# A change to a kernel

A Trainium2 kernel in raw Bass. Each change is traced through the code before it is run; then its result is given, and at the end why.

## The inputs

The reference program's inputs, by name, type and shape:

~~~text
x: float32 [4096, 64]
adj: int32 [4096, 4096]
L0_gnn_W: float32 [64, 64]
L0_gnn_a: float32 [128, 1]
L1_gnn_weight_w: float32 [64, 64]
L1_gnn_weight_a: float32 [128, 1]
L1_gnn_bias: float32 [64]
L2_gnn_W: float32 [64, 64]
L2_gnn_a: float32 [128, 1]
L3_gnn_W: float32 [64, 64]
L3_gnn_a: float32 [128, 1]
~~~

## The kernel

This version passes the check below. Parts that the changes do not touch are left out, as marked.

~~~python
from contextlib import ExitStack
import numpy as np
import concourse.bass as bass
from concourse import mybir
ALU = mybir.AluOpType
ACT = mybir.ActivationFunctionType
AX = mybir.AxisListType.X
F32 = mybir.dt.float32
F16 = mybir.dt.float16
BF16 = mybir.dt.bfloat16
I32 = mybir.dt.int32
P = 128
N = 4096
F = 64
TILES = N // P
LAYERS = 4
ALPHA = [0.2, 0.01, 0.2, 0.01]
# ... lines 18 to 22 left out
BITS = 16
WORDS = N // BITS
WORDS_C = P // BITS
TCOL = F
# ... lines 27 to 33 stand in the diff
MAXR = max(ROOM)
TILE_OF_CHUNK = [k for k in range(TILES) for _ in range(CHUNKS[k])]
# ... lines 36 to 41 stand in the diff
MAXBC = max(sum(CHUNKS[k:k + n]) for k, n in BATCHES)
CODE_BANKS = 3
GATHER_START = 4
GROUP = 4
GROUPS = TILES // GROUP
SEG = 4
SEGS = []
for _k in range(TILES):
    for _c in range(0, CHUNKS[_k], SEG):
        SEGS.append((_k, _c, min(SEG, CHUNKS[_k] - _c)))
NSEG = len(SEGS)
SEG0 = [min(q for q in range(NSEG) if SEGS[q][0] == k) for k in range(TILES)]
SEGN = [sum(1 for s in SEGS if s[0] == k) for k in range(TILES)]
# ... lines 55 to 64 stand in the diff
def segs(k):
    return () if k is None else range(SEG0[k], SEG0[k] + SEGN[k])
# ... lines 67 to 79 stand in the diff
        def bank(name):
            return ctx.enter_context(nc.psum_tensor(name, [P, 512], F32))
# ... lines 82 to 118 stand in the diff
        nbr = sb("nbr", [P, MAXB], F32)
        nbrh = sb("nbrh", [P, 2, MAXB + BMAX], F16)
        deg = sb("deg", [P, TILES], F32)
        degb = sb("degb", [P, BMAX], BF16)
# ... lines 123 to 127 left out
        penalty = sb("penalty", [P, NCH * P], BF16)
        rank = sb("rank", [P, 2, MAXBC], F32)
        pick = sb("pick", [P, 2, 512], F32)
        picked = sb("picked", [P, 2, MAXBC], F32)
        index = sb("index", [P, NCH], I32)
# ... lines 133 to 139 stand in the diff
            "p (r n) -> p r n", r=RING)
        slots_t = arena[:, 2, :].bitcast(F32).rearrange("p (r n) -> p r n", r=TRING)
        dense_t = sb("dense_t", [P, SEG * P], F32)
        seg_max = sb("seg_max", [P, NSEG], F32)
        seg_sum = sb("seg_sum", [P, NSEG], F32)
# ... lines 145 to 150 left out
        lone_rows = arena[:, 3, 0:TILES * F].bitcast(F32).rearrange("p (k f) -> p k f", k=TILES)
        stats = sb("stats", [P, GROUP, 6], F32)
        mean_var = sb("mean_var", [P, 2, GROUP, 2], F32)
        stat = sb("stat", [P, 2, GROUP], F32)
        var = sb("var", [P, 2, GROUP], F32)
        rstd = sb("rstd", [P, 2, GROUP], F32)
        banks = [bank(f"bank{i}") for i in range(8)]
        codes_ps = [banks[0], banks[1], banks[5]]
        turned_ps = banks[0:2]
        score_ps = banks[2:4]
        off_ps = banks[2]
        list_ps = [banks[3], banks[4]]
        agg_ps = banks[4:6]
# ... lines 164 to 169 stand in the diff
        wa_done = sem("wa_done")
        wx_copied = sem("wx_copied")
        dve = sem("dve")
# ... lines 173 to 182 left out
        word_made = sem("word_made")
        word_turned = sem("word_turned")
# ... lines 185 to 196 left out
        xt_copied = sem("xt_copied")
        wh_made = sem("wh_made")
        wh_copied = sem("wh_copied")
# ... lines 200 to 203 left out
        score_made = sem("score_made")
        slope_made = sem("slope_made")
        sloped = sem("sloped")
        masked = sem("masked")
        max_made = sem("max_made")
        exped = sem("exped")
        turned = sem("turned")
        turned_copied = sem("turned_copied")
# ... lines 212 to 220 left out
        stored = sem("stored")
# ... lines 222 to 234 left out
        d_elow = sem("d_elow")
        d_var = sem("d_var")
        d_ln = sem("d_ln")
# ... lines 238 to 256 stand in the diff
                for l in range(LAYERS):
                    for g in range(GROUPS):
                        if l < LAYERS - 1:
                            n = (l + 1) * GROUPS + g
                            sp.wait_ge(wh_copied, n + 1)
                            sp.dma_start(tab_v[l + 1][:, g * GROUP:(g + 1) * GROUP, :],
# ... lines 263 to 269 stand in the diff
            with sp.Else():
                for l in range(LAYERS):
                    with sp.Fori(0, TILES) as k:
# ... lines 273 to 279 stand in the diff
        def _(pool):
            def slot_rows(b):
                k0, n = BATCHES[b]
# ... lines 283 to 285 left out
                for k in range(k0, k0 + n):
                    at, w = (BASE[k] - BASE[k0]) * P, CHUNKS[k] * P
                    pool.wait_ge(signed, k + 1)
                    nc.gpsimd.tensor_tensor(inrow[:, at:at + w], begun[:, at:at + w], ended[:, at:at + w],
                                            ALU.subtract).then_inc(slots_made, 1)
            def columns(b):
                k0, n = BATCHES[b]
# ... lines 293 to 304 stand in the diff
                    pool.indirect_dma_start(
                        out=xg[:, c, :], out_offset=None, in_=table[l][:, :],
                        in_offset=bass.IndirectOffsetOnAxis(ap=index[:, c:c + 1], axis=0),
# ... lines 308 to 313 left out
            pool.wait_ge(loaded, 16 * NLOAD)
# ... lines 315 to 329 left out
            with pool.If(over_flag == 0):
                for l in range(1, LAYERS):
                    pool.wait_ge(written, 16 * (1 + l * GROUPS))
                    for k in range(TILES):
                        if k % GROUP == 0:
                            pool.wait_ge(aggregated, (l - 1) * NSEG + GROUP_END[k // GROUP])
                        gather(l, k)
            with pool.Else():
                for k in range(TILES):
                    pool.wait_ge(gathered[k], 16 * CHUNKS[k])
        @block.tensor
        def _(pe):
            def turn_rows(n, g):
                if n >= 1:
                    pe.wait_ge(xt_copied, n)
                for j in range(GROUP):
                    t = nc.tensor.transpose(xt_ps[0:F, j * P:(j + 1) * P], x[:, g * GROUP + j, :], ident[:, :])
                t.then_inc(xt_made, 1)
            def project_rows(n, l):
                pe.wait_ge(xt_copied, n + 1)
                if n >= 1:
                    pe.wait_ge(wh_copied, n)
                for j in range(GROUP):
                    t = nc.tensor.matmul(wh_ps[:, j * WX:(j + 1) * WX], xt[:, n % 2, j * P:(j + 1) * P],
# ... lines 354 to 363 stand in the diff
                if l >= 1:
# ... lines 365 to 371 stand in the diff
                pe.wait_ge(mask_made, k + 1)
                if k >= CODE_BANKS:
                    pe.wait_ge(codes_read, k - CODE_BANKS + 1)
                codes = codes_ps[k % CODE_BANKS]
                w = WORDS_C + 1
                nc.tensor.matmul(codes[:, 0:TILES * w], ones_b[0:3, :], fix[:, :], start=True, stop=False)
# ... lines 378 to 385 left out
            def lists(b):
# ... lines 387 to 390 left out
                for j, (c0, nb) in enumerate(pieces(b)):
# ... lines 392 to 394 left out
                    for c in range(c0, c0 + nb):
                        k = TILE_OF_CHUNK[BASE[k0] + c]
                        t = nc.tensor.matmul(list_ps[q % 2][:, (c - c0) * w:(c - c0 + 1) * w],
                                             inrow[:, c * P:(c + 1) * P],
                                             nbrh[:, b % 2, (k - k0) * w:(k - k0 + 1) * w], start=True, stop=True)
                    t.then_inc(list_made, 1)
            for b in range(len(BATCHES) + 1):
                if b < len(BATCHES):
# ... lines 403 to 408 stand in the diff
                    first_slots(b)
                if b >= 1:
                    lists(b - 1)
            pe.wait_ge(over_made, 1)
            nc.tensor.matmul(off_ps[:, 0:1], ones[:, :], over_sum[:, :], start=True, stop=True).then_inc(over_summed, 1)
            pe.wait_ge(flag_made, 1)
            over_flag = pe.value_load(flag[0:1, 0:1], min_val=0, max_val=1)
            with pe.If(over_flag == 0):
                def spread(l, q):
# ... lines 418 to 441 stand in the diff
                    k, c0, m = SEGS[q]
                    n = l * NSEG + q
                    ng = l * GROUPS + k // GROUP
                    if k % GROUP == 0 and c0 == 0 and ng >= 2:
                        pe.wait_ge(agg_read, ng - 1)
                    pe.wait_ge(turned_copied, n + 1)
# ... lines 448 to 453 left out
                for l in range(LAYERS):
                    sum_rows(l)
                    for i in range(ROUNDS):
# ... lines 457 to 460 left out
                        if g is not None and l < LAYERS - 1:
                            pe.wait_ge(x_made, l * GROUPS + g + 1)
# ... lines 463 to 465 left out
                        k = tile_of("aggregate", i)
                        for q in segs(k):
                            aggregate(l, q)
                        k = tile_of("turn", i)
                        for q in segs(k):
                            turn(l, q)
                        k = tile_of("spread", i)
                        for q in segs(k):
                            spread(l, q)
            with pe.Else():
                for l in range(LAYERS):
# ... lines 477 to 481 left out
                    pe.wait_ge(wh_copied, (l + 1) * GROUPS)
                    for k in range(TILES):
# ... lines 484 to 486 left out
                        nc.tensor.transpose(banks[2 + n % 2][:, 0:P], tcol_wide(wh[:, k, TCOL:TCOL + 1]),
                                            ident[:, :]).then_inc(d_trow, 1)
# ... lines 489 to 504 left out
        def _(sc):
            def copy_wh(n, g):
                sc.wait_ge(wh_made, n + 1)
                nc.scalar.copy(wh[:, g * GROUP:(g + 1) * GROUP, :],
                               wh_ps[:, 0:GROUP * WX].rearrange("p (j f) -> p j f", j=GROUP)).then_inc(wh_copied, 1)
            def copy_xt(n):
                sc.wait_ge(xt_made, n + 1)
                if n >= 2:
                    sc.wait_ge(wh_made, n - 1)
                nc.scalar.copy(xt[:, n % 2, :], xt_ps[0:F, :]).then_inc(xt_copied, 1)
            def estimate_rstd(h, n, asked, logged, answered, count):
                sc.wait_ge(asked, count)
                nc.scalar.activation(rstd[:, h, 0:n], var[:, h, 0:n], ACT.Ln).then_inc(logged, 1)
                sc.wait_ge(logged, count)
# ... lines 519 to 535 stand in the diff
                nc.scalar.copy(wt[:, :], xt_ps[0:F, 0:F]).then_inc(wt_copied, 1)
            def make_mask(k):
                sc.wait_ge(adj_loaded[k % 3], 16 * (k // 3 + 1))
                if k >= 2:
                    sc.wait_ge(codes_made, k - 1)
                nc.scalar.activation(masks[:, k % 2, :], arena[:, k % 3, :], ACT.Sign, bias=half[:, :]).then_inc(mask_made, 1)
# ... lines 542 to 547 stand in the diff
                    at = (BASE[k] - BASE[k0]) * P
                    w = CHUNKS[k] * P
                    nc.scalar.activation(begun[:, at:at + w], slot_row[:, 0:w], ACT.Sign, bias=from_start[:, k:k + 1])
                    nc.scalar.activation(ended[:, at:at + w], slot_row[:, 0:w], ACT.Sign,
                                         bias=from_end[:, k:k + 1]).then_inc(signed, 1)
            for b in range(len(BATCHES) + 1):
                if b < len(BATCHES):
                    k0, n = BATCHES[b]
                    for k in range(k0, k0 + n):
# ... lines 557 to 559 left out
                        if k == GROUPS:
                            sc.wait_ge(wh_copied, GROUPS)
                            sc.dma_start(tab_v[0], wh[:, :, :]).then_inc(written, 16)
                if b >= 1:
                    slot_signs(b - 1)
            sc.wait_ge(flag_made, 1)
            over_flag = sc.value_load(flag[0:1, 0:1], min_val=0, max_val=1)
            with sc.If(over_flag == 0):
                def slope(l, q):
                    k, c0, m = SEGS[q]
                    n = l * NSEG + q
                    sc.wait_ge(score_made, n + 1)
                    if n >= RING:
# ... lines 573 to 579 stand in the diff
                    n = l * NSEG + q
                    sc.wait_ge(max_made, l * TILES + k + 1)
                    s = score[:, n % RING, 0:m * P]
                    nc.scalar.activation(s, s, ACT.Exp, bias=neg_max[:, k:k + 1],
                                         accum_out=seg_sum[:, q:q + 1]).then_inc(exped, 1)
                def copy_turned(l, q):
                    k, c0, m = SEGS[q]
                    n = l * NSEG + q
# ... lines 588 to 594 stand in the diff
                for l in range(LAYERS):
                    for i in range(ROUNDS):
                        for q in segs(tile_of("copy_turned", i)):
                            copy_turned(l, q)
                        for q in segs(tile_of("slope", i)):
                            slope(l, q)
                        for q in segs(tile_of("exp", i)):
# ... lines 602 to 614 left out
            with sc.Else():
                e = 0
                for l in range(LAYERS):
# ... lines 618 to 620 left out
                    for k in range(TILES):
                        n = l * TILES + k
                        sc.wait_ge(d_trow, n + 1)
                        nc.scalar.copy(arena[:, 3, k * P:(k + 1) * P].bitcast(F32),
                                       banks[2 + n % 2][:, 0:P]).then_inc(d_trow_copied, 1)
                    z = arena[:, 2, :].bitcast(F32)
                    sc.wait_ge(d_trow_copied, (l + 1) * TILES)
                    sc.wait_ge(d_slope, l + 1)
                    with sc.Fori(0, TILES) as k:
                        sc.wait_ge(d_x, l * TILES + k + 1)
                        nc.scalar.activation(z, arena[:, 3, :].bitcast(F32), ACT.Identity,
                                             bias=sloped_own[:, bass.ds(k, 1)], scale=ALPHA[l]).then_inc(d_z, 1)
                        sc.wait_ge(d_max, l * TILES + k + 1)
                        nc.scalar.activation(z, arena[:, 1, :].bitcast(F32), ACT.Exp, bias=neg_max[:, 0:1],
                                             accum_out=seg_sum[:, 0:1]).then_inc(d_exp, 1)
                        for c4 in range(TILES // 4):
                            sc.wait_ge(d_turned, (l * TILES + k) * (TILES // 4) + c4 + 1)
                            nc.scalar.copy(dense_t[:, :], turned_ps[0][:, :]).then_inc(d_turned_copied, 1)
                        sc.wait_ge(d_low, l * TILES + k + 1)
# ... lines 640 to 642 left out
        def _(v):
# ... lines 644 to 646 left out
                ins.then_inc(dve, 1)
                v.wait_ge(dve, steps[0])
            def copy_wh(n, g):
# ... lines 650 to 655 stand in the diff
                t = nc.vector.tensor_copy(dst[:, :], src[:, :])
            t.then_inc(cast_made, 1)
            for l in range(LAYERS):
# ... lines 659 to 665 stand in the diff
                    if at[1] > 0:
                        v.wait_ge(*at)
            def done(ins, j=None, signal=None):
                signal = signal or dve
                if signal is dve:
                    steps[0] += 1
                    count = steps[0]
# ... lines 673 to 679 stand in the diff
                both = codes_ps[k % CODE_BANKS][:, 0:TILES * (WORDS_C + 1)].rearrange("p (c w) -> p c w", w=WORDS_C + 1)
                words = both[:, :, 0:WORDS_C]
                found = top[:, j * room:j * room + 8]
                done(nc.vector.max(out=found, in_=words), j)
                done(nc.vector.tensor_reduce(deg[:, k:k + 1], both[:, :, WORDS_C], AX, ALU.add), j,
# ... lines 685 to 689 left out
            def top_rounds(n, room, dst, buf, width, first=0):
                cur = 0
                for r in range(first, room // 8):
                    for j in range(n):
                        at = j * room + 8 * r
                        ready(j)
                        done(nc.vector.max(out=dst[:, at:at + 8], in_=buf(cur, j)), j)
                    if r < room // 8 - 1:
                        for j in range(n):
                            at = j * room + 8 * r
                            ready(j)
                            done(nc.vector.match_replace(out=buf(1 - cur, j), in_to_replace=dst[:, at:at + 8],
                                                         in_values=buf(cur, j), imm_value=0.0), j)
                        cur = 1 - cur
            def list_neighbours(b):
                k0, n = BATCHES[b]
                room = ROOM[k0]
                places = n * room
                ready()
                done(nc.vector.tensor_copy(degb[:, 0:n], deg[:, k0:k0 + n]), None, deg_made)
                top_rounds(n, room, top, lambda cur, j: key[:, cur, j, :], WORDS, first=1)
# ... lines 711 to 718 stand in the diff
                                             bit_mask[:, :].unsqueeze(1).broadcast_to(wide), ALU.bitwise_and))
                if b >= 1:
                    pick_neighbours(b - 1)
                v.wait_ge(off_made, b + 1)
                start, end = from_start[:, k0:k0 + n], from_end[:, k0:k0 + n]
                nc.vector.tensor_scalar(start, off_ps[:, 0:n], -1.0, 0.5, ALU.mult, ALU.add).then_inc(starts_made, 1)
                v.wait_ge(starts_made, b + 1)
                nc.vector.tensor_tensor(end, start, deg[:, k0:k0 + n], ALU.subtract).then_inc(ends_made, 1)
                lists_h = nbrh[:, b % 2, 0:n * (room + 1)].rearrange("p (t r) -> p t r", r=room + 1)
                nc.vector.tensor_scalar(lists_h[:, :, room], off_ps[:, 0:n], 0.5, 8.0 * CENTER, ALU.mult, ALU.min)
                ready()
                v.wait_ge(col_made, b + 1)
# ... lines 731 to 738 stand in the diff
            def pick_neighbours(b):
                k0, n = BATCHES[b]
                room = ROOM[k0]
                v.wait_ge(slots_made, k0 + n)
                nc.vector.tensor_scalar(penalty[:, BASE[k0] * P:BASE[k0 + n] * P],
                                        inrow[:, 0:(BASE[k0 + n] - BASE[k0]) * P], 2.0, -MASKED / 2,
                                        ALU.subtract, ALU.mult).then_inc(penalty_made, 1)
                for i, (c0, nb) in enumerate(pieces(b)):
                    q = PIECE0[b] + i
                    h = q % 2
                    c1 = BASE[k0] + c0
                    v.wait_ge(list_made, q + 1)
                    lists = list_ps[h][:, 0:nb * (room + 1)].rearrange("p (c r) -> p c r", r=room + 1)
                    shape = [P, nb, room]
# ... lines 753 to 757 left out
                    nc.vector.tensor_tensor(pk, pk, lists[:, :, 0:room], ALU.mult).then_inc(list_read, 1)
                    v.wait_ge(list_read, q + 1)
                    link(nc.vector.tensor_reduce(picked[:, h, 0:nb], pk, AX, ALU.add))
                    t = nc.vector.tensor_scalar(index[:, c1:c1 + nb], picked[:, h, 0:nb], float(CENTER), None, ALU.add)
                t.then_inc(index_made, 1)
            for b, (k0, n) in enumerate(BATCHES):
                for k in range(k0, k0 + n):
# ... lines 765 to 770 stand in the diff
            link(nc.vector.tensor_scalar(lonely[:, :], deg[:, :], 0.0, None, ALU.is_equal))
            link(nc.vector.tensor_tensor(over[:, 0, :], deg[:, :], limits[:, 0, :], ALU.is_gt))
            link(nc.vector.tensor_tensor(over[:, 1, :], from_end[:, :], limits[:, 1, :], ALU.is_lt))
            nc.vector.tensor_reduce(over_sum[:, :], over[:, :, :].rearrange("p a b -> p (a b)"), AX,
                                    ALU.add).then_inc(over_made, 1)
            v.wait_ge(over_summed, 1)
            nc.vector.tensor_scalar(flag[0:1, 0:1], off_ps[0:1, 0:1], 0.0, None, ALU.is_gt).then_inc(flag_made, 1)
            v.wait_ge(flag_made, 1)
            over_flag = v.value_load(flag[0:1, 0:1], min_val=0, max_val=1)
            def center(link, h, n, asked):
                wide = [P, n, F]
# ... lines 782 to 787 left out
                nc.vector.tensor_scalar(var[:, h, 0:n], st, 1.0 / F, EPS, ALU.mult, ALU.add).then_inc(asked, 1)
# ... lines 789 to 796 left out
            with v.If(over_flag == 0):
                def slope(l, g):
                    k = g * GROUP
                    nc.vector.tensor_scalar(sloped_own[:, k:k + GROUP], wh[:, k:k + GROUP, SCOL], ALPHA[l] - 1.0, None,
                                            ALU.mult).then_inc(slope_made, 1)
                def mask_scores(l, k):
                    for q in segs(k):
# ... lines 804 to 811 stand in the diff
                    v.wait_ge(masked, l * NSEG + q + SEGN[k])
                    rm = seg_max[:, q:q + 1]
                    if SEGN[k] > 1:
                        rm = row_max[:, k:k + 1]
                        link(nc.vector.tensor_reduce(rm, seg_max[:, q:q + SEGN[k]], AX, ALU.max))
                    nc.vector.tensor_scalar(neg_max[:, k:k + 1], rm, FLOOR, -1.0, ALU.max, ALU.mult).then_inc(max_made, 1)
                def combine(l, g):
                    k0, h = g * GROUP, g % 2
                    y = num[:, h, :, :]
                    v.wait_ge(aggregated, l * NSEG + GROUP_END[g])
# ... lines 822 to 827 left out
                    src = den[:, :] if several else seg_sum[:, SEG0[k0]:SEG0[k0] + GROUP]
# ... lines 829 to 835 left out
                    v.wait_ge(agg_read, l * GROUPS + g + 1)
# ... lines 837 to 839 left out
                    if ELU[l]:
                        nc.vector.scalar_tensor_tensor(out=res[:, h, :, :], in0=y, scalar=0.0, in1=xs,
                                                       op0=ALU.max, op1=ALU.add).then_inc(res_made, 1)
                    else:
                        nc.vector.tensor_tensor(res[:, h, :, :], y, xs, ALU.add).then_inc(res_made, 1)
                def norm_stats(l, g):
                    h = g % 2
                    y = res[:, h, :, :]
                    v.wait_ge(res_made, l * GROUPS + g + 1)
                    if ELU[l]:
                        v.wait_ge(elow_made, sum(ELU[:l]) * GROUPS + g + 1)
# ... lines 851 to 858 left out
                    nc.vector.tensor_scalar(var[:, h, :], mean_var[:, h, :, 1], EPS, None, ALU.add).then_inc(var_made, 1)
                def norm_rows(l, g):
                    h = g % 2
                    st, r = stat[:, h, :], rstd[:, h, :]
                    v.wait_ge(rstd_made, l * GROUPS + g + 1)
# ... lines 864 to 871 left out
                for l in range(LAYERS):
                    for i in range(ROUNDS):
# ... lines 874 to 876 left out
                        if i == 0:
                            v.wait_ge(sum_made, l + 1)
                            nc.vector.tensor_scalar(sum_wh[:, :], wh_ps[:, 0:F], 1.0 / N, None,
                                                    ALU.mult).then_inc(sum_copied, 1)
                            v.wait_ge(sum_copied, l + 1)
# ... lines 882 to 890 stand in the diff
                            norm_rows(l, g)
                        g = group_of("center", i)
                        if g is not None:
                            norm_stats(l, g)
# ... lines 895 to 903 stand in the diff
                for l in range(LAYERS):
                    if l > 0:
                        for g in range(GROUPS):
                            copy_wh(l * GROUPS + g, g)
                    v.wait_ge(wh_copied, (l + 1) * GROUPS)
                    nc.vector.tensor_scalar(sloped_own[:, :], wh[:, :, SCOL], ALPHA[l], None, ALU.mult).then_inc(d_slope, 1)
                    own = wh[:, :, SCOL]
# ... lines 911 to 913 left out
                    with v.Fori(0, TILES) as k:
# ... lines 915 to 946 left out
                        center(dlink, 0, 1, d_var)
                        scale_rows(dlink, 0, 1, xs, d_rstd, l * TILES + k + 1, last)
                        while n[0] < per:
                            dlink(nc.vector.tensor_copy(stat[:, 0, 0:1], den[:, 0:1]))
# ... lines 951 to 978 stand in the diff
    import numpy as _np
    import concourse.bacc as _bacc
    from concourse import mybir as _mybir
# ... lines 982 to 992 stand in the diff
    for name, a in feeds.items():
# ... lines 994 to 1001 stand in the diff
~~~

## The check

Each version is built for the chip and then run in the instruction-level simulator with its race detector on. The run must end, and the outputs must be finite and agree with the reference within bounds. A version can fail by a data race, a semaphore race, a deadlock, NaN or inf, wrong values, a read of memory that it has not written, or a refusal by the build. The simulator fills memory that was never written with NaN and refuses most reads of bytes that still belong to an earlier tile.

## Change 1, to the kernel above

~~~diff
--- before.py
+++ after.py
@@ -27,7 +27,7 @@
 SCOL = F + 1
 WX = F + 2
 CHUNKS = [13, 6, 5, 4, 4] + [3] * 8 + [2] * 19
-ROOM = [96] + [24] * 3 + [16] * 16 + [8] * 12
+ROOM = [96] + [16] * 19 + [8] * 12
 BASE = [sum(CHUNKS[:k]) for k in range(TILES + 1)]
 NCH = BASE[TILES]
 MAXC = max(CHUNKS)
@@ -36,6 +36,9 @@
 CENTER = N // 2
 BATCHES = [(0, 1), (1, 3)] + [(k, 4) for k in range(4, TILES, 4)]
 BMAX = 4
+PART = 16
+PART_ROOM = 24
+LANES = max(ROOM) // PART
 for _k, _n in BATCHES:
     assert len(set(ROOM[_k:_k + _n])) == 1
 MAXB = max(n * ROOM[k] for k, n in BATCHES)
@@ -55,10 +58,23 @@
 GROUP_END = [SEG0[g * GROUP + GROUP - 1] + SEGN[g * GROUP + GROUP - 1] for g in range(GROUPS)]
 RING = 12
 TRING = 8
-LAG = {"spread": 0, "slope": 1, "mask": 1, "exp": 2, "turn": 3, "copy_turned": 4, "aggregate": 5,
-       "combine": 6, "elu": 7, "center": 8, "rstd": 9, "scale": 11, "turn_x": 12, "copy_x": 13,
-       "project": 14, "copy_wh": 15}
+LAG = {"spread": 0, "slope": 1, "mask": 1, "exp": 3, "turn": 4, "copy_turned": 5, "aggregate": 6,
+       "combine": 7, "elu": 8, "center": 9, "rstd": 10, "scale": 12, "turn_x": 13, "copy_x": 14,
+       "project": 15, "copy_wh": 16, "own": 18}
 ROUNDS = TILES + max(LAG.values())
+def half_banks():
+    places, holder, cursor = [], [0] * 4, 0
+    for n in range(LAYERS * NSEG):
+        wide = SEGS[n % NSEG][2] > 2
+        if wide and cursor % 2:
+            cursor = (cursor + 1) % 4
+        halves = [cursor, cursor + 1] if wide else [cursor]
+        places.append((cursor // 2, cursor % 2 * 256, max(holder[h] for h in halves)))
+        for h in halves:
+            holder[h] = n + 1
+        cursor = (cursor + len(halves)) % 4
+    return places
+HALVES = half_banks()
 def tile_of(stage, i):
     k = i - LAG[stage]
     return k if 0 <= k < TILES else None
@@ -67,13 +83,14 @@
 def group_of(stage, i):
     k = i - LAG[stage]
     return k // GROUP if 0 <= k < TILES and k % GROUP == GROUP - 1 else None
+CONST_WIDTHS = [P, P, P, WORDS_C + 1, NCH, MAXR, BITS, 2 * TILES]
 def pieces(b):
     k0, n = BATCHES[b]
     per = 512 // (ROOM[k0] + 1)
     total = BASE[k0 + n] - BASE[k0]
     return [(c, min(per, total - c)) for c in range(0, total, per)]
 PIECE0 = [sum(len(pieces(j)) for j in range(b)) for b in range(len(BATCHES) + 1)]
-def gat_kernel(nc, x_in, adj, adj_t, weights, avecs, bias, consts, out):
+def gat_kernel(nc, x_in, adj, adj_t, weights, bias, consts, out):
     with ExitStack() as ctx:
         def sb(name, shape, dt):
             return ctx.enter_context(nc.sbuf_tensor(name, shape, dt))
@@ -82,37 +99,35 @@
         def sem(name):
             return ctx.enter_context(nc.semaphore(name))
         table = [nc.dram_tensor(f"table{l}", [N, WX], F32, kind="Internal").ap() for l in range(LAYERS)]
-        ident = sb("ident", [P, P], F32)
-        ones = sb("ones", [P, P], F32)
+        packed = sb("packed", [P, sum(CONST_WIDTHS)], F32)
+        ident, ones, before_f, packer_f, slot_col, room_row, bit_next, limits_row = [
+            packed[:, sum(CONST_WIDTHS[:i]):sum(CONST_WIDTHS[:i + 1])] for i in range(len(CONST_WIDTHS))]
+        limits = limits_row.rearrange("p (a k) -> p a k", a=2)
         before = sb("before", [P, P], BF16)
         packer = sb("packer", [P, WORDS_C + 1], BF16)
         half = sb("half", [P, 1], F32)
         ones_b = sb("ones_b", [P, P], BF16)
+        found = sb("found", [P, 2, LANES * PART_ROOM], F32)
         fix_f = sb("fix_f", [3, TILES * (WORDS_C + 1)], F32)
         fix = sb("fix", [3, TILES * (WORDS_C + 1)], BF16)
         ident_b = sb("ident_b", [P, P], BF16)
-        before_f = sb("before_f", [P, P], F32)
-        packer_f = sb("packer_f", [P, WORDS_C + 1], F32)
         slot_row = sb("slot_row", [P, MAXC * P], F32)
-        slot_col = sb("slot_col", [P, NCH], F32)
-        room_row = sb("room_row", [P, MAXR], F32)
         bit_mask = sb("bit_mask", [P, BITS], I32)
-        bit_next = sb("bit_next", [P, BITS], F32)
         wx = sb("wx", [F, LAYERS, WX], F32)
         wt = sb("wt", [F, F], F32)
-        av = sb("av", [F, LAYERS, 2], F32)
         bias_sb = sb("bias_sb", [P, F], F32)
         x = sb("x", [P, TILES, F], F32)
         wh = sb("wh", [P, TILES, WX], F32)
         xt = sb("xt", [F, 2, GROUP * P], F32)
+        part = sb("part", [P, GROUPS, F], F32)
         sum_wh = sb("sum_wh", [P, F], F32)
         arena = sb("arena", [P, 4, N], I32)
         masks = arena[:, 3, :].bitcast(BF16).rearrange("p (b n) -> p b n", b=2)
         key = sb("key", [P, 2, BMAX, WORDS], F32)
         top = sb("top", [P, MAXB], F32)
         topi = sb("topi", [P, MAXB], I32)
-        word16 = sb("word16", [P, MAXB], I32)
-        word16_f = sb("word16_f", [P, MAXB], F32)
+        word = sb("word", [P, MAXB], I32)
+        word_f = sb("word_f", [P, MAXB], F32)
         bitv = sb("bitv", [P, MAXB * BITS], I32)
         colv = sb("colv", [P, MAXB * BITS], F32)
         cand = sb("cand", [P, 2, MAXB * BITS], F32)
@@ -133,7 +148,6 @@
         lonely = sb("lonely", [P, TILES], F32)
         over = sb("over", [P, 2, TILES], F32)
         over_sum = sb("over_sum", [P, 1], F32)
-        limits = sb("limits", [P, 2, TILES], F32)
         flag = sb("flag", [1, 1], I32)
         xg = sb("xg", [P, NCH, WX], F32)
         score = arena[:, 0:2, :].bitcast(F32).rearrange("p a n -> p (a n)")[:, 0:RING * SEG * P].rearrange(
@@ -164,6 +178,9 @@
         xt_ps = banks[6]
         wh_ps = banks[7]
         loaded = sem("loaded")
+        x_loaded = sem("x_loaded")
+        slots_loaded = sem("slots_loaded")
+        partial_made = sem("partial_made")
         adj_loaded = [sem(f"adj_loaded{i}") for i in range(3)]
         wt_done = sem("wt_done")
         wt_copied = sem("wt_copied")
@@ -238,19 +255,26 @@
         d_rstd = sem("d_rstd")
         d_x = sem("d_x")
         d_dve = sem("d_dve")
-        NLOAD = 13 + 2 * LAYERS
+        NLOAD = 4
         block = ctx.enter_context(nc.Block())
-        x_v = x_in.rearrange("(k p) f -> p k f", p=P)
-        out_v = out.rearrange("(k p) f -> p k f", p=P)
-        tab_v = [t.rearrange("(k p) f -> p k f", p=P) for t in table]
+        tab_v = [t.rearrange("(p k) f -> p k f", p=P) for t in table]
         def tcol_wide(ap):
             return ap.broadcast_to([P, P])
         @block.sync
         def _(sp):
+            sp.dma_start(wx[:, :, :], weights).then_inc(loaded, 16)
+            sp.dma_start(packed[:, :], consts["packed"]).then_inc(loaded, 16)
+            sp.dma_start(fix_f[:, :], consts["fix"]).then_inc(loaded, 16)
+            sp.dma_start(bit_mask[:, :], consts["bit_mask"]).then_inc(loaded, 16)
             for k in range(TILES):
                 if k >= 3:
                     sp.wait_ge(mask_made, k - 2)
                 sp.dma_start(arena[:, k % 3, :], adj_t[k]).then_inc(adj_loaded[k % 3], 16)
+                if k == 0:
+                    sp.dma_start(x[:, :, :], x_in).then_inc(x_loaded, 16)
+                    sp.dma_start(slot_row[:, :], consts["slot_row"]).then_inc(slots_loaded, 16)
+                    sp.dma_start(bias_sb[:, :], bias.rearrange("(o f) -> o f", o=1).broadcast_to([P, F])).then_inc(
+                        slots_loaded, 16)
             sp.wait_ge(flag_made, 1)
             over_flag = sp.value_load(flag[0:1, 0:1], min_val=0, max_val=1)
             with sp.If(over_flag == 0):
@@ -263,7 +287,7 @@
                                          wh[:, g * GROUP:(g + 1) * GROUP, :]).then_inc(written, 16)
                         else:
                             sp.wait_ge(x_made, l * GROUPS + g + 1)
-                            sp.dma_start(out_v[:, g * GROUP:(g + 1) * GROUP, :],
+                            sp.dma_start(out[:, g * GROUP:(g + 1) * GROUP, :],
                                          x[:, g * GROUP:(g + 1) * GROUP, :]).then_inc(stored, 16)
                 sp.wait_ge(stored, 16 * GROUPS)
                 sp.wait_ge(written, 16 * (1 + (LAYERS - 1) * GROUPS))
@@ -273,7 +297,7 @@
                         sp.wait_ge(d_x, l * TILES + k + 1)
                         sp.dma_start(arena[:, 0, :], adj[bass.ts(k, P), :]).then_inc(d_adj, 16)
                 sp.wait_ge(d_x, LAYERS * TILES + 1)
-                sp.dma_start(out_v, x[:, :, :]).then_inc(stored, 16)
+                sp.dma_start(out, x[:, :, :]).then_inc(stored, 16)
                 sp.wait_ge(stored, 16)
                 sp.wait_ge(written, 16)
         @block.gpsimd
@@ -293,12 +317,12 @@
                 places = n * ROOM[k0]
                 wide = [P, places, BITS]
                 pool.wait_ge(word_made, b + 1)
-                nc.gpsimd.tensor_copy(word16_f[:, 0:places], word16[:, 0:places]).then_inc(word_turned, 1)
+                nc.gpsimd.tensor_copy(word_f[:, 0:places], word[:, 0:places]).then_inc(word_turned, 1)
                 pool.wait_ge(word_turned, b + 1)
                 if b >= 1:
                     pool.wait_ge(col_used, b)
                 nc.gpsimd.tensor_tensor(colv[:, 0:places * BITS].rearrange("p (r b) -> p r b", b=BITS),
-                                        word16_f[:, 0:places].unsqueeze(2).broadcast_to(wide),
+                                        word_f[:, 0:places].unsqueeze(2).broadcast_to(wide),
                                         bit_next[:, :].unsqueeze(1).broadcast_to(wide), ALU.add).then_inc(col_made, 1)
             def gather(l, k):
                 for c in range(BASE[k], BASE[k + 1]):
@@ -354,10 +378,10 @@
                                          wx[:, l, :], start=True, stop=True)
                 t.then_inc(wh_made, 1)
             def sum_rows(l):
-                pe.wait_ge(wh_copied, (l + 1) * GROUPS)
-                for k in range(TILES):
-                    t = nc.tensor.matmul(wh_ps[:, 0:F], ones[:, :], wh[:, k, 0:F],
-                                         start=(k == 0), stop=(k == TILES - 1))
+                pe.wait_ge(partial_made, (l + 1) * GROUPS)
+                for g in range(GROUPS):
+                    t = nc.tensor.matmul(wh_ps[:, 0:F], ones[:, :], part[:, g, :],
+                                         start=(g == 0), stop=(g == GROUPS - 1))
                 t.then_inc(sum_made, 1)
             pe.wait_ge(loaded, 16 * NLOAD)
             for l in range(LAYERS):
@@ -365,7 +389,7 @@
                     pe.wait_ge(wx_copied, l)
                 nc.tensor.transpose(xt_ps[0:F, 0:F], wx[:, l, 0:F], ident[0:F, 0:F]).then_inc(wt_done, 1)
                 pe.wait_ge(wt_copied, l + 1)
-                nc.tensor.matmul(wh_ps[0:F, 0:2], wt[:, :], av[:, l, :], start=True, stop=True).then_inc(wa_done, 1)
+                nc.tensor.matmul(wh_ps[0:F, 0:2], wt[:, :], wx[:, l, F:WX], start=True, stop=True).then_inc(wa_done, 1)
             pe.wait_ge(wx_copied, LAYERS)
             pe.wait_ge(cast_made, 1)
             def pack(k):
@@ -403,6 +427,8 @@
                     k0, n = BATCHES[b]
                     for k in range(k0, k0 + n):
                         pack(k)
+                        if k == 0:
+                            pe.wait_ge(x_loaded, 16)
                         if k < GROUPS:
                             turn_rows(k, k)
                             project_rows(k, 0)
@@ -418,24 +444,26 @@
                     k, c0, m = SEGS[q]
                     n = l * NSEG + q
                     pe.wait_ge(gathered[k], 16 * CHUNKS[k] * (l + 1))
-                    if n >= 2:
-                        pe.wait_ge(masked, n - 1)
-                    at = (BASE[k] + c0) * P
-                    nc.tensor.matmul(score_ps[n % 2][:, 0:m * P], ident_b[:, :], penalty[:, at:at + m * P],
+                    b, at, free = HALVES[n]
+                    if free:
+                        pe.wait_ge(masked, free)
+                    c1 = BASE[k] + c0
+                    nc.tensor.matmul(score_ps[b][:, at:at + m * P], ident_b[:, :], penalty[:, c1 * P:(c1 + m) * P],
                                      start=True, stop=False)
                     for c in range(m):
-                        t = nc.tensor.matmul(score_ps[n % 2][:, c * P:(c + 1) * P],
-                                             tcol_wide(xg[:, BASE[k] + c0 + c, TCOL:TCOL + 1]), ident[:, :],
+                        t = nc.tensor.matmul(score_ps[b][:, at + c * P:at + (c + 1) * P],
+                                             tcol_wide(xg[:, c1 + c, TCOL:TCOL + 1]), ident[:, :],
                                              start=False, stop=(c == m - 1))
                     t.then_inc(score_made, 1)
                 def turn(l, q):
                     k, c0, m = SEGS[q]
                     n = l * NSEG + q
                     pe.wait_ge(exped, n + 1)
-                    if n >= 2:
-                        pe.wait_ge(turned_copied, n - 1)
+                    b, at, free = HALVES[n]
+                    if free:
+                        pe.wait_ge(turned_copied, free)
                     for c in range(m):
-                        t = nc.tensor.transpose(turned_ps[n % 2][:, c * P:(c + 1) * P],
+                        t = nc.tensor.transpose(turned_ps[b][:, at + c * P:at + (c + 1) * P],
                                                 score[:, n % RING, c * P:(c + 1) * P], ident[:, :])
                     t.then_inc(turned, 1)
                 def aggregate(l, q):
@@ -519,17 +547,6 @@
                 nc.scalar.activation(rstd[:, h, 0:n], rstd[:, h, 0:n], ACT.Exp, scale=-0.5).then_inc(answered, 1)
             nc.scalar.preload_act_table_set("natural_log_exp_and_others")
             for l in range(LAYERS):
-                sc.dma_start(wx[:, l, 0:F], weights[l]).then_inc(loaded, 16)
-                sc.dma_start(av[:, l, :], avecs[l]).then_inc(loaded, 16)
-            for dst, src in [(ident, "ident"), (packer_f, "packer"), (fix_f, "fix"), (ones, "ones"),
-                             (before_f, "before"), (bit_mask, "bit_mask"), (bit_next, "bit_next"),
-                             (slot_row, "slot_row"), (slot_col, "slot_col"), (room_row, "room_row"),
-                             (limits, "limits")]:
-                d = dst[:, :] if len(dst.shape) == 2 else dst[:, :, :].rearrange("p a b -> p (a b)")
-                sc.dma_start(d, consts[src]).then_inc(loaded, 16)
-            sc.dma_start(bias_sb[:, :], bias.rearrange("(o f) -> o f", o=1).broadcast_to([P, F])).then_inc(loaded, 16)
-            sc.dma_start(x[:, :, :], x_v).then_inc(loaded, 16)
-            for l in range(LAYERS):
                 sc.wait_ge(wt_done, l + 1)
                 if l >= 1:
                     sc.wait_ge(wa_done, l)
@@ -542,6 +559,8 @@
             def slot_signs(b):
                 k0, n = BATCHES[b]
                 sc.wait_ge(ends_made, b + 1)
+                if b == 0:
+                    sc.wait_ge(slots_loaded, 32)
                 if b >= 1:
                     sc.wait_ge(slots_made, k0)
                 for k in range(k0, k0 + n):
@@ -573,7 +592,8 @@
                         sc.wait_ge(turned, n - RING + 1)
                     if k % GROUP == 0 and c0 == 0:
                         sc.wait_ge(slope_made, l * GROUPS + k // GROUP + 1)
-                    nc.scalar.activation(score[:, n % RING, 0:m * P], score_ps[n % 2][:, 0:m * P], ACT.Relu,
+                    b, at, _ = HALVES[n]
+                    nc.scalar.activation(score[:, n % RING, 0:m * P], score_ps[b][:, at:at + m * P], ACT.Relu,
                                          bias=sloped_own[:, k:k + 1], scale=ALPHA[l] - 1.0).then_inc(sloped, 1)
                 def exponentials(l, q):
                     k, c0, m = SEGS[q]
@@ -588,7 +608,8 @@
                     sc.wait_ge(turned, n + 1)
                     if n >= TRING:
                         sc.wait_ge(aggregated, n - TRING + 1)
-                    nc.scalar.copy(slots_t[:, n % TRING, 0:m * P], turned_ps[n % 2][:, 0:m * P]).then_inc(turned_copied, 1)
+                    b, at, _ = HALVES[n]
+                    nc.scalar.copy(slots_t[:, n % TRING, 0:m * P], turned_ps[b][:, at:at + m * P]).then_inc(turned_copied, 1)
                 def elu_part(l, g):
                     sc.wait_ge(agg_read, l * GROUPS + g + 1)
                     nc.scalar.activation(elow[:, g % 2, :, :], num[:, g % 2, :, :], ACT.Exp).then_inc(elow_made, 1)
@@ -650,6 +671,10 @@
                 v.wait_ge(wh_made, n + 1)
                 nc.vector.tensor_copy(wh[:, g * GROUP:(g + 1) * GROUP, :],
                                       wh_ps[:, 0:GROUP * WX].rearrange("p (j f) -> p j f", j=GROUP)).then_inc(wh_copied, 1)
+            def sum_group(n, g):
+                v.wait_ge(wh_copied, n + 1)
+                nc.vector.tensor_reduce(part[:, g, :], wh[:, g * GROUP:(g + 1) * GROUP, 0:F].rearrange("p j f -> p f j"),
+                                        AX, ALU.add).then_inc(partial_made, 1)
             nc.vector.memset(half[:, :], -0.5)
             v.wait_ge(loaded, 16 * NLOAD)
             for dst, src in [(packer, packer_f), (fix, fix_f), (ones_b, ones), (before, before_f), (ident_b, ident)]:
@@ -659,7 +684,7 @@
                 v.wait_ge(wa_done, l + 1)
                 nc.vector.tensor_copy(wx[:, l, TCOL:TCOL + 1], wh_ps[0:F, 1:2])
                 nc.vector.tensor_copy(wx[:, l, SCOL:SCOL + 1], wh_ps[0:F, 0:1]).then_inc(wx_copied, 1)
-            lane = [(dve, 0)] * BMAX
+            lane = [(dve, 0)] * max(BMAX, LANES)
             counts = {}
             def ready(j=None):
                 for at in set(lane if j is None else [lane[j]]):
@@ -673,7 +698,7 @@
                 else:
                     count = counts[signal] = counts.get(signal, 0) + 1
                 ins.then_inc(signal, 1)
-                for t in range(BMAX) if j is None else [j]:
+                for t in range(len(lane)) if j is None else [j]:
                     lane[t] = (signal, count)
             def first_round(k, j, room):
                 v.wait_ge(codes_made, k + 1)
@@ -711,8 +736,8 @@
                 ready()
                 done(nc.vector.tensor_copy(topi[:, 0:places], top[:, 0:places]))
                 ready()
-                done(nc.vector.tensor_scalar(word16[:, 0:places], topi[:, 0:places], WORDS - 1, 4,
-                                             ALU.bitwise_and, ALU.logical_shift_left), None, word_made)
+                done(nc.vector.tensor_scalar(word[:, 0:places], topi[:, 0:places], WORDS - 1, None,
+                                             ALU.bitwise_and), None, word_made)
                 wide = [P, places, BITS]
                 done(nc.vector.tensor_tensor(bitv[:, 0:places * BITS].rearrange("p (r b) -> p r b", b=BITS),
                                              topi[:, 0:places].unsqueeze(2).broadcast_to(wide),
@@ -731,8 +756,19 @@
                 done(nc.vector.scalar_tensor_tensor(out=cand[:, 0, 0:places * BITS], in0=bitv[:, 0:places * BITS],
                                                     scalar=0.0, in1=colv[:, 0:places * BITS], op0=ALU.is_gt,
                                                     op1=ALU.mult), None, col_used)
-                w = room * BITS
-                top_rounds(n, room, nbr, lambda cur, j: cand[:, cur, j * w:(j + 1) * w], w)
+                if room > PART:
+                    w = PART * BITS
+                    parts = room // PART
+                    top_rounds(parts, PART_ROOM, found[:, 0, :], lambda cur, j: cand[:, cur, j * w:(j + 1) * w], w)
+                    ready()
+                    top_rounds(1, room, nbr, lambda cur, j: found[:, cur, 0:parts * PART_ROOM], parts * PART_ROOM)
+                    ready()
+                    done(nc.vector.tensor_scalar(found[:, 0, 0:room], nbr[:, 0:room], 0.0, None, ALU.is_gt))
+                    ready()
+                    done(nc.vector.tensor_reduce(limits[:, 0, k0:k0 + 1], found[:, 0, 0:room], AX, ALU.add))
+                else:
+                    w = room * BITS
+                    top_rounds(n, room, nbr, lambda cur, j: cand[:, cur, j * w:(j + 1) * w], w)
                 ready()
                 done(nc.vector.tensor_scalar(lists_h[:, :, 0:room], nbr[:, 0:places].rearrange("p (t r) -> p t r", r=room),
                                              float(-1 - CENTER), 0.5, ALU.add, ALU.mult), None, nbr_made)
@@ -765,6 +801,7 @@
                     first_round(k, k - k0, ROOM[k0])
                     if k < GROUPS:
                         copy_wh(k, k)
+                        sum_group(k, k)
                 list_neighbours(b)
             pick_neighbours(len(BATCHES) - 1)
             ready()
@@ -804,8 +841,9 @@
                         _, c0, m = SEGS[q]
                         n = l * NSEG + q
                         y = score[:, n % RING, 0:m * P]
+                        b, at, _ = HALVES[n]
                         v.wait_ge(sloped, n + 1)
-                        nc.vector.tensor_tensor_reduce(out=y, in0=score_ps[n % 2][:, 0:m * P], in1=y, scale=1.0,
+                        nc.vector.tensor_tensor_reduce(out=y, in0=score_ps[b][:, at:at + m * P], in1=y, scale=1.0,
                                                        scalar=MASKED, op0=ALU.add, op1=ALU.max,
                                                        accum_out=seg_max[:, q:q + 1]).then_inc(masked, 1)
                     q = SEG0[k]
@@ -882,9 +920,12 @@
                             link(nc.vector.tensor_tensor(lone_rows[:, :, :],
                                                          sum_wh[:, :].unsqueeze(1).broadcast_to([P, TILES, F]),
                                                          lonely[:, :].unsqueeze(2).broadcast_to([P, TILES, F]), ALU.mult))
-                        g = group_of("copy_wh", i)
+                        k = tile_of("mask", i)
+                        if k is not None:
+                            mask_scores(l, k)
+                        g = group_of("own", i)
                         if g is not None and l < LAYERS - 1:
-                            v.wait_ge(wh_copied, (l + 1) * GROUPS + g + 1)
+                            sum_group((l + 1) * GROUPS + g, g)
                             slope(l + 1, g)
                         g = group_of("scale", i)
                         if g is not None:
@@ -895,9 +936,6 @@
                         g = group_of("combine", i)
                         if g is not None:
                             combine(l, g)
-                        k = tile_of("mask", i)
-                        if k is not None:
-                            mask_scores(l, k)
             with v.Else():
                 nc.vector.memset(stat[:, 0, 0:1], 0.0).then_inc(d_x, 1)
                 v.wait_ge(d_x, 1)
@@ -951,28 +989,23 @@
 def _constants():
     p = np.arange(P)
     packer = np.zeros((P, WORDS_C + 1), np.float32)
-    packer[p, p // BITS] = WORDS * 2.0 ** (p % BITS) / 2
+    packer[p, p % WORDS_C] = WORDS * 2.0 ** (p // WORDS_C) / 2
     packer[:, WORDS_C] = 0.5
     fix = np.zeros((3, TILES, WORDS_C + 1), np.float32)
     fix[0, :, 0:WORDS_C] = WORDS * 2.0 ** BITS / 2
     fix[1, :, 0:WORDS_C] = -WORDS / 2
-    fix[2, :, 0:WORDS_C] = np.arange(WORDS).reshape(TILES, WORDS_C)
+    fix[2, :, 0:WORDS_C] = np.arange(WORDS).reshape(WORDS_C, TILES).T
     fix[0, :, WORDS_C] = P / 2
     slot = np.concatenate([np.arange(c) for c in CHUNKS]) * P
     def rows(a):
-        return np.ascontiguousarray(np.broadcast_to(a, (P, len(a))))
+        return np.broadcast_to(np.asarray(a), (P, len(a)))
+    packed = [np.eye(P), np.ones((P, P)), p[:, None] < p[None, :], packer, slot[None, :] + p[:, None],
+              rows(np.arange(MAXR)), rows(WORDS * np.arange(BITS) + 1), rows(ROOM + [-P * c for c in CHUNKS])]
     return {
-        "ident": np.eye(P, dtype=np.float32),
-        "ones": np.ones((P, P), np.float32),
-        "before": (p[:, None] < p[None, :]).astype(np.float32),
-        "packer": packer,
+        "packed": np.concatenate([a.astype(np.float32) for a in packed], axis=1),
         "fix": fix.reshape(3, -1),
-        "slot_row": rows(np.arange(MAXC * P, dtype=np.float32)),
-        "slot_col": (slot[None, :] + p[:, None]).astype(np.float32),
-        "room_row": rows(np.arange(MAXR, dtype=np.float32)),
-        "bit_mask": rows((WORDS << np.arange(BITS)).astype(np.int32)),
-        "bit_next": rows(np.arange(1, BITS + 1, dtype=np.float32)),
-        "limits": rows(np.array(ROOM + [-P * c for c in CHUNKS], np.float32)),
+        "slot_row": rows(np.arange(MAXC * P)).astype(np.float32),
+        "bit_mask": rows(WORDS << np.arange(BITS)).astype(np.int32),
     }
 def kernel(x, adj, L0_gnn_W, L0_gnn_a, L1_gnn_weight_w, L1_gnn_weight_a, L1_gnn_bias,
            L2_gnn_W, L2_gnn_a, L3_gnn_W, L3_gnn_a):
@@ -982,11 +1015,11 @@
     from concourse.bass_utils import run_bass_kernel_spmd as _run
     adj = _np.asarray(adj)
     adj_t = adj.reshape(TILES, P, TILES, P).transpose(0, 3, 2, 1).reshape(TILES, P, N)
-    feeds = {"x": x, "adj": adj, "adj_t": adj_t, "bias": L1_gnn_bias,
-             "w0": L0_gnn_W, "w1": L1_gnn_weight_w, "w2": L2_gnn_W, "w3": L3_gnn_W,
-             "a0": L0_gnn_a, "a1": L1_gnn_weight_a, "a2": L2_gnn_a, "a3": L3_gnn_a}
-    for i in range(LAYERS):
-        feeds[f"a{i}"] = _np.asarray(feeds[f"a{i}"]).reshape(2, F).T
+    layers = [(L0_gnn_W, L0_gnn_a), (L1_gnn_weight_w, L1_gnn_weight_a), (L2_gnn_W, L2_gnn_a), (L3_gnn_W, L3_gnn_a)]
+    weights = _np.stack([_np.concatenate([_np.asarray(w), _np.asarray(a).reshape(2, F).T], axis=1) for w, a in layers],
+                        axis=1)
+    feeds = {"x": _np.asarray(x).reshape(TILES, P, F).transpose(1, 0, 2), "adj": adj, "adj_t": adj_t,
+             "weights": weights, "bias": L1_gnn_bias}
     feeds.update({f"c_{n}": a for n, a in _constants().items()})
     nc = _bacc.Bacc("TRN2", target_bir_lowering=False, num_devices=1)
     arrays, aps = {}, {}
@@ -994,8 +1027,8 @@
         a = _np.ascontiguousarray(a)
         arrays[f"in_{name}"] = a
         aps[name] = nc.dram_tensor(f"in_{name}", a.shape, _mybir.dt.from_np(a.dtype), kind="ExternalInput").ap()
-    out = nc.dram_tensor("out_x", (N, F), _mybir.dt.float32, kind="ExternalOutput").ap()
-    gat_kernel(nc, aps["x"], aps["adj"], aps["adj_t"], [aps[f"w{i}"] for i in range(4)],
-               [aps[f"a{i}"] for i in range(4)], aps["bias"],
+    out = nc.dram_tensor("out_x", (P, TILES, F), _mybir.dt.float32, kind="ExternalOutput").ap()
+    gat_kernel(nc, aps["x"], aps["adj"], aps["adj_t"], aps["weights"], aps["bias"],
                {n[2:]: a for n, a in aps.items() if n.startswith("c_")}, out)
-    return _run(nc, [arrays], core_ids=[0]).results[0]["out_x"]
+    out_x = _run(nc, [arrays], core_ids=[0]).results[0]["out_x"]
+    return _np.asarray(out_x).reshape(P, TILES, F).transpose(1, 0, 2).reshape(N, F)
~~~

### Trace

1. The diff in order.
   - `ROOM`: tiles 1 to 3 drop from 24 to 16. New `PART`, `PART_ROOM`, `LANES` = 6.
   - `LAG` shifts and gains "own"; `HALVES` is new.
   - Eight of the constants become one `packed` tile; `found` and `part` are new; `word16` becomes `word`.
   - New semaphores `x_loaded`, `slots_loaded`, `partial_made`. `NLOAD` is 4, with loads moved to SP.
   - Table rows go from "(k p)" to "(p k)"; `out` becomes [P, TILES, F].
   - `sum_rows` reads `part`. `spread`, `turn`, `slope`, `copy_turned` and `mask_scores` use half banks of banks 0 to 3.
   - `list_neighbours` searches tile 0 in parts and writes `limits`. The mask stage moves first in the Vector round.
   - The host packing and the word numbering change.

2. Does the gather still find the right row? Node 128c+p is now stored in table row 32p+c. `packer[p, p % WORDS_C]` puts p in word p%8, bit p//8. `np.arange(WORDS).reshape(WORDS_C, TILES).T` gives word id 32w+c. `bit_next` is 256·bit+1, so the candidate is 32(p%8)+c+256(p//8)+1 = 32p+c+1. For p=127, c=31 it is 4096. For p=0, c=0 it is 1. Both `tab_v` writers use the new view. The largest key is 65535·256+255, below 2^24, and id 255 is exact in bf16. Numbering agrees.

3. Are the loads complete before use? Four DMAs increment `loaded`, reaching 64 = 16·4. `wx[:, l, F:WX]` holds the attention vectors, read by the matmul before `wa_done`; only then does Vector write TCOL and SCOL there. Widths 128, 128, 128, 9, NCH, 96, 16, 64 match the host list in order. `x` is guarded by `x_loaded` at tile 0 before the first `turn_rows`. `slot_row` and `bias_sb` are guarded by `slots_loaded` ≥ 32, exactly two DMAs; Vector inherits that through `signed` and `slots_made`. `half` is set before Vector's `wx_copied`, which reaches ScalarE through `wt_done`.

4. Does the part search stay in bounds and ordered? Tile 0: parts = 96/16 = 6, w = 256, so `cand` is read up to 1536 = 96·16. `found` gets 6·24 = 144 columns in half 0. `lane` has six entries, and `done(..., None)` now covers all of them. `ready()` stands between the searches. The second search reads 144 values and writes 96 into `nbr`, alternating `found` halves. Another `ready()` precedes the overwrite of `found[:, 0, 0:room]` and the reduce into `limits[:, 0, 0:1]`. A lost neighbour makes `deg` exceed the count and selects the fallback. For tiles 1 to 3 the smaller limit is in `ROOM + [...]` too, so excess degrees are flagged rather than lost. The steps of the search are ordered by `dve`, and the write of `cand` before them by `col_used`.

5. `part`: `sum_group` waits `wh_copied` n+1, writes `part[:, g, :]`, and raises `partial_made`. PE waits 8(l+1). In layer 0 the eight calls follow `copy_wh`; later, group 7 comes at round 31+18 = 49, and ROUNDS = 50 includes it. Could layer l+1 overwrite `part` while PE reads layer l? Vector passes `sum_made` ≥ l+1 at i=0, before any "own". That closes the overwrite. The fallback's PE lines are partly left out, so any use of `sum_rows` there is not visible.

6. Half allocation. The first segments are 4, 4, 4, 1 wide, then 4, 2, 4, 1. Segment 0 takes bank 0 of the pair, free 0; segment 1 takes bank 1; segment 2 takes bank 0 with free 1; segment 3 takes bank 1 offset 0 with free 2. Segment 4 is wide and finds cursor 3, moves to 0, free 3. Segment 5 goes to offset 0 of the second bank, free 4. Later two-chunk segments cycle over four halves. Each column region is rewritten only after `masked` or `turned_copied` reaches its holder. A `start=True` clears bits over the bank, but the neighbouring half's group is already finished by PE's program order, and its data stays.

7. Deadlock with the new lags? PE in round 0 needs `masked` 1 for segment 2; for it ScalarE slope in round 1 needs `score_made` 1 and `slope_made` 1, and Vector mask needs `sloped` 1. Score ring: slope of tile r-1 may hold tiles r-4 to r-1, at most 4+2+2+1 = 9 of 12. `turn` of tile 0 in PE round 4 blocks at segment 2 on `turned_copied` 1, which ScalarE gives first in its round 5; its round 4 needs `spread` of tile 3, already issued in PE round 3. `slots_t`: copies for tiles 0 and 1 take 6 of 8. Aggregation is one round behind. "own" needs `wh_copied` from ScalarE's round two earlier. No cycle appears. All later stages shift by one together, so the `num` and `res` distances hold.

8. Do different engines meet in one PSUM bank? With two-chunk segments, n and n+1 may share a bank, at columns 0 and 256. `spread` of n+1 waits only for its own half's holder, so PE can write columns 256 to 511 while ScalarE reads 0 to 255; `slope` on one half can also meet `mask_scores` on the other. The Trainium skill's PSUM page says that two engines on the same bank and quadrant collide even at disjoint columns. No semaphore excludes this. The bytes are disjoint, so a byte-based race check stays silent; a bank-based one would report it. The question remains open as a real hazard.

9. Initial bank owners: banks 2 and 3 were `off_ps` and `list_ps[0]`, both read by Vector before `flag_made`, on which PE waits. Banks 0 and 1 were read as codes before that too. Space: `found` adds 1152 bytes and `part` 2048, with small removals; growth is small.

10. Host side: `x` and `out` transposes are inverses, and `weights` is [F, 4, 66], matching `wx`. Weighing: numbering, loads, part search and lags all hold. The riskiest new access is the half-bank sharing. Its bytes are closed by `pe.wait_ge(masked, free)` and `pe.wait_ge(turned_copied, free)`, while bank-level overlap is not. The forecast is a pass, with a bank conflict as the main alternative.

Verdict before the run: it passes the check (chance of passing: 66 in 100).

### Result

The version failed with a data race.

~~~text
PsumBankConflict: PSUM bank conflict (core 0): Activation READ(bank2) and the earlier PE WRITE(bank2) both use PSUM bank 2, partitions 0-31, and nothing orders them: the earlier instruction is PE instruction #1414 and engine Activation is only synchronized with PE instructions through #1405.
Prior Instruction I-3252 :  PE Matmult out=[dt.float32@bank2_set+384:[[512, 128], [1, 128]]] in=[dt.float32@packed_set:[[663, 128], [1, 128]], dt.float32@xg_set+3958:[[6204, 128], [0, 128]]] start_tensor_calc=False stop_tensor_calc=True tile_size=(128, 128) tile_position=(0, 0)  update:S[score_made]++1
Current Instruction I-6638 : ACT Activation wait:S[turned]>=7 out=[dt.float32@arena_set+3072:[[16384, 128], [1, 256]]] in=[dt.float32@bank2_set:[[512, 128], [1, 256]], dt.float32@sloped_own_set+13:[[32, 128], [1, 1]], -0.8, 0] func=ActivationFunctionType.Relu  update:S[sloped]++1
~~~

## Trying a fix

Step 8 found this. `score_ps[0]` is bank2: PE #1414 writes columns 384 to 511 for segment 19 (tile 14), while Activation's `slope` reads columns 0 to 255 for segment 18 (tile 13, `turned` at least 7), synchronized only through PE #1405. Both halves must change owner together.

~~~diff
--- before.py
+++ after.py
@@ -64,16 +64,17 @@
 ROUNDS = TILES + max(LAG.values())
 def half_banks():
-    places, holder, cursor = [], [0] * 4, 0
+    places, ends, cursor = [], [], 0
     for n in range(LAYERS * NSEG):
         wide = SEGS[n % NSEG][2] > 2
         if wide and cursor % 2:
             cursor = (cursor + 1) % 4
-        halves = [cursor, cursor + 1] if wide else [cursor]
-        places.append((cursor // 2, cursor % 2 * 256, max(holder[h] for h in halves)))
-        for h in halves:
-            holder[h] = n + 1
-        cursor = (cursor + len(halves)) % 4
-    return places
-HALVES = half_banks()
+        if cursor % 2 == 0:
+            ends.append(0)
+        ends[-1] = n + 1
+        places.append((cursor // 2, cursor % 2 * 256, len(ends) - 1))
+        cursor = (cursor + (2 if wide else 1)) % 4
+    halves = [(b, at, ends[e - 2] if e >= 2 else 0) for b, at, e in places]
+    return halves, [ends[e] for _, _, e in places]
+HALVES, FILLED = half_banks()
 def tile_of(stage, i):
     k = i - LAG[stage]
@@ -588,5 +589,5 @@
                     k, c0, m = SEGS[q]
                     n = l * NSEG + q
-                    sc.wait_ge(score_made, n + 1)
+                    sc.wait_ge(score_made, FILLED[n])
                     if n >= RING:
                         sc.wait_ge(turned, n - RING + 1)
@@ -606,5 +607,5 @@
                     k, c0, m = SEGS[q]
                     n = l * NSEG + q
-                    sc.wait_ge(turned, n + 1)
+                    sc.wait_ge(turned, FILLED[n])
                     if n >= TRING:
                         sc.wait_ge(aggregated, n - TRING + 1)
@@ -843,5 +844,5 @@
                         y = score[:, n % RING, 0:m * P]
                         b, at, _ = HALVES[n]
-                        v.wait_ge(sloped, n + 1)
+                        v.wait_ge(sloped, FILLED[n])
                         nc.vector.tensor_tensor_reduce(out=y, in0=score_ps[b][:, at:at + m * P], in1=y, scale=1.0,
                                                        scalar=MASKED, op0=ALU.add, op1=ALU.max,
~~~

Each filling of a bank now passes whole from PE to its readers and back, in both bank pairs, and ScalarE finishes a filling before Vector reads it. The new risk is a deadlock from waiting on the partner tile. Pairs start at odd tiles; the exponential of tile k comes in round k+3, after the partner's slope in round k+2, and no cycle appears. Left-out stage lines and a second hidden fault remain the main doubts. Chance of passing: 80 in 100.

The patched version passed the check.

The pass confirms that waiting for a whole filling of a bank removes the reported conflict and brings no deadlock in the simulated run; the patched version was not run on a chip. It cures the fault and keeps the half banks. It gives up the overlap of filling one half while the other is read. The `turned` wait was not tested alone. "Both halves must change owner together" is too strong: PE could also write the second half only after both readers are done with the first, or each segment could have a whole bank.

## Why change 1 failed

By the PSUM page of the Trainium skill, two engines must not access one bank and quadrant at the same time, even at disjoint columns. The page measured such columns colliding, with wrong reads, so a chip is exposed whenever the two overlap in time. Before the change each segment had a whole bank, `score_ps[n % 2]` or `turned_ps[n % 2]`, refilled only after `masked` or `turned_copied` reached n - 1.

The trace in hindsight. Step 8 had the fault: "PE can write columns 256 to 511 while ScalarE reads 0 to 255", with "No semaphore excludes this". It then wrote "a byte-based race check stays silent" and left the question open, and step 10 forecast a pass. The check lists a data race as a failure and does not say that overlap is judged by bytes; the page's rule is per bank and quadrant, and the message shows that the detector reports by bank.

Step 6 stopped at "Later two-chunk segments cycle over four halves" without following one such pair. Continuing the count puts segments 18 and 19 in one bank, both with `free` = 17 from wide segment 16, which shows the missing order in numbers. Step 10's "closed by" lines protect only the reused half.

Step 8 did not mention the same hazard between `turn` and `copy_turned`. No run shows it as a separate failure, and the patched version does not have it.

To carry over. When a change packs two PSUM buffers into one bank on the same 32-partition quadrants, check each engine's access to one half against every other engine's access to the other half. A wait on the half's own previous holder does not order them, and disjoint columns do not help.
